# A change to a kernel

A Trainium2 kernel in raw Bass for eight cores. Each change is traced through the code before it is run; then its result is given, and at the end why.

## The inputs

The reference program's inputs, by name, type and shape, before any split over the cores:

~~~text
L0_attn_a_x: float32 [2, 2048, 256]
L0_attn_a_wq: float32 [256, 48]
L0_attn_a_wk: float32 [256, 48]
L0_attn_a_wv: float32 [256, 256]
L0_attn_a_wo: float32 [256, 256]
L0_attn_a_head_dirs: float32 [16, 3]
L0_attn_a_scale: float32 [1]
L0_attn_b_w_qkv: float32 [768, 256]
L0_attn_b_b_qkv: float32 [768]
L0_attn_b_w_out: float32 [256, 256]
L0_attn_b_b_out: float32 [256]
L0_ffn_router_w: float32 [256, 8]
L0_ffn_router_b: float32 [8]
L0_ffn_expert_w: float32 [8, 256, 256]
L0_ffn_expert_b: float32 [8, 256]
~~~

## The kernel

This version passes the check below. Parts that the changes do not touch are left out, as marked.

~~~python
from contextlib import ExitStack
import numpy as np
import concourse.bass as bass
from concourse import mybir
F32 = mybir.dt.float32
BF16 = mybir.dt.bfloat16
ALU = mybir.AluOpType
ACT = mybir.ActivationFunctionType
AX = mybir.AxisListType.X
ds = bass.ds
P = 128
N_CORES = 8
B, T, C, H = 2, 2048, 256, 16
HD = C // H
KC = C // P
NT = T // P
CH = 4
NCH = NT // CH
# ... lines 19 to 23 left out
CHUNK_STEPS = 3
# ... lines 25 to 37 left out
PAIRS = NT // 2
BY_PE = (5, 7, 9, 11, 13, 15)
PSC = 3
# ... lines 41 to 48 left out
def hybrid_kernel(nc, io):
    with ExitStack() as whole:
        def sb(name, shape, dt=F32, ctx=whole):
            return ctx.enter_context(nc.sbuf_tensor(name, shape, dt))
        def ps(name, shape, dt=F32, ctx=whole):
            return ctx.enter_context(nc.psum_tensor(name, shape, dt))
        VO = sb("VO", [P, H, NT, HD])
        STATS = sb("STATS", [P, 2, NT])
        MEAN, RS = STATS[:, 0, :], STATS[:, 1, :]
        identf = sb("identf", [P, P])
        X = sb("X", [P, NT, C])
        own_out = X[:, CH:CH + OWN_TILES, :]
        parts_a = {s: nc.dram_tensor(f"parts_a_{s}", [H, len(A_TERMS), A_D, T], BF16).ap() for s in "qk"}
        parts_b = {s: nc.dram_tensor(f"parts_b_{s}", [H, 3, HD, T], BF16).ap() for s in "qk"}
# ... lines 63 to 65 left out
        def chunk_stats(link, n, scratch):
# ... lines 67 to 70 left out
            link(last)
# ... lines 72 to 74 left out
            link(last)
            nc.vector.tensor_scalar(MEAN[:, ds(n * CH, CH)], meanvar[:, :, 0], 1.0, None, ALU.mult)
            link(nc.vector.tensor_scalar(RS[:, ds(n * CH, CH)], meanvar[:, :, 1], LN_EPS, None, ALU.add))
# ... lines 78 to 80 left out
        def rstd_stage(name):
            with ExitStack() as ctx:
                rooted = ctx.enter_context(nc.semaphore(name + "_rooted"))
                with nc.Block() as block:
# ... lines 85 to 88 left out
                    def _(dve):
                        dve.wait_ge(rooted, 1)
                        nc.vector.reciprocal(RS[:], RS[:])
        def load_stage():
            with ExitStack() as ctx:
# ... lines 94 to 96 left out
                steps = ctx.enter_context(nc.semaphore("ld_steps"))
# ... lines 98 to 223 left out
        def attention_a_stage():
            units1 = [(i, c, min(c + BANK, (i + 1) * P)) for i in range(NT) for c in range(0, (i + 1) * P, BANK)]
            units2 = [(i, max(i * P, c), c + BANK) for i in range(NT) for c in range(0, T, BANK) if c + BANK > i * P]
            n1, n2 = len(units1), len(units2)
            pt_bufs = 4
            with ExitStack() as ctx:
# ... lines 230 to 236 left out
                vst = [sb(f"aa_vst{i}", [P, NT, 32], ctx=ctx) for i in range(2)]
# ... lines 238 to 240 left out
                pmax = sb("aa_pmax", [P, CH, NT], ctx=ctx)
                negmax = sb("aa_negmax", [P, NT], ctx=ctx)
                mrest = sb("aa_mrest", [P, NT], ctx=ctx)
                mparts = sb("aa_mparts", [P, P], BF16, ctx=ctx)
                zeros = sb("aa_zeros", [P, NT], ctx=ctx)
                word = sb("aa_word", [P, 1], ctx=ctx)
                mrow = sb("aa_mrow", [3 * NT, P], BF16, ctx=ctx)
# ... lines 248 to 274 left out
                with nc.Block() as block:
# ... lines 276 to 310 left out
                    def _(dve):
                        link = Linked(dve, clear_steps)
                        for stack in q1 + k1:
                            nc.vector.memset(stack[:].bitcast(mybir.dt.uint32), 0)
                        for v in vst:
                            link(nc.vector.memset(v[:], 0.0))
                            nc.vector.memset(v[:, :, HD], 1.0)
# ... lines 318 to 323 left out
                        def normalise(head):
                            dve.wait_ge(u_turned, head + 1)
                            nc.vector.reciprocal(rsum[:], u_view[:, :, :, HD]).then_inc(summed, 1)
                            dve.wait_ge(summed, head + 1)
                            nc.vector.tensor_tensor(head_out(head), u_view[:, :, :, 0:HD],
                                                    rsum[:].unsqueeze(3).broadcast_to([P, CH, CH, HD]),
# ... lines 330 to 354 left out
                    def _(pool):
# ... lines 356 to 363 left out
                        def copy_values(head, par):
                            src = VO[:, ds(head, 1), :, :].rearrange("p a t d -> p (a t) d")
                            nc.gpsimd.tensor_copy(vst[par][:, :, 0:HD], src).then_inc(v_copied, 1)
                        def split_max(head):
                            pool.wait_ge(max_steps, head * max_links + max_links)
                            pool.wait_ge(m_turned, head)
                            high, mid, low = (mparts[:, i * NT:(i + 1) * NT] for i in range(3))
# ... lines 371 to 379 left out
                        def step(s, par, half):
                            if has_head(s, 1):
                                if not at_first(s):
                                    pool.wait_ge(pv_done, s * NT)
# ... lines 384 to 389 left out
                    def _(act):
                        def copy_acc(head):
                            act.wait_ge(pv_done, head * NT + NT)
                            act.wait_ge(u_turned, head)
                            nc.scalar.activation(u[:], acc[:], ACT.Copy).then_inc(acc_copied, 1)
                        def copy_max_row(head):
                            act.wait_ge(m_turned, head + 1)
                            act.wait_ge(m_in, head * 16)
                            nc.scalar.activation(mrow[:], psM[0:3 * NT, :], ACT.Copy).then_inc(m_row, 1)
                        copy_max_row(0)
                        def step(s, par, half):
                            for n, (i, c0, c1) in enumerate(units2):
# ... lines 402 to 406 left out
                                if not (at_first(s) and i < pt_bufs):
                                    act.wait_ge(pv_done, s * NT + (i + 1 - pt_bufs))
# ... lines 409 to 414 left out
                    def _(pe):
# ... lines 416 to 439 left out
                        def product(head, par, i):
# ... lines 441 to 445 left out
                            for j in range(CH):
                                mm = times_values(acc, j, vst[par][:, i, :], pt[i % pt_bufs][:], i, (i == 0, i == NT - CH + j))
# ... lines 448 to 463 left out
                        def step(s, par, half):
# ... lines 465 to 491 left out
                            for i in range(NT - LAG, NT):
# ... lines 493 to 496 left out
        def out_project_stage(name, w_name, b_name, load_next, n_chunks):
            with ExitStack() as ctx:
# ... lines 499 to 511 left out
                with nc.Block() as block:
# ... lines 513 to 557 left out
                    def _(dve):
# ... lines 559 to 564 left out
                        def back(c):
                            link = Linked(dve, stat_steps, c * (CHUNK_STEPS + (1 if b_name else 0)))
                            x_chunk = X[:, c * CH:(c + 1) * CH, :]
                            if b_name:
                                link(nc.vector.tensor_tensor(x_chunk, x_chunk, bias[:].unsqueeze(1).broadcast_to([P, CH, C]), ALU.add))
# ... lines 570 to 572 left out
                            chunk_stats(link, c, st)
# ... lines 574 to 594 left out
        def ffn_stage(name, weights, n_chunks, stats_after):
            ew, eb, rw, rb, countdown, w_in = weights
            HALF = NE // 2
            with ExitStack() as ctx:
# ... lines 599 to 628 left out
                with nc.Block() as block:
                    @block.scalar
                    def _(act):
# ... lines 632 to 634 left out
                        def chunk(n, par, more):
# ... lines 636 to 639 left out
                            if more:
# ... lines 641 to 645 left out
                    def _(pe):
# ... lines 647 to 663 left out
                        def chunk(n, par, more):
# ... lines 665 to 681 left out
                            for u in range(3, units):
                                if u == 5 and more:
# ... lines 684 to 689 left out
                    def _(dve):
# ... lines 691 to 695 left out
                        def route(n):
                            link = Linked(dve, router_steps, n * router_links)
                            dve.wait_ge(logits_ready, n + 1)
                            link(nc.vector.tensor_tensor(logit[:], psL, over_tokens(rb[:]), ALU.add))
                            link(nc.vector.tensor_reduce(top[:], logit[:], AX, ALU.max))
                            nc.vector.tensor_tensor(logit[:], logit[:], over_experts(top[:]), ALU.subtract).then_inc(shifted, 1)
                            dve.wait_ge(exped, n + 1)
                            link(nc.vector.tensor_reduce(total[:], prob[:], AX, ALU.add))
                            link(nc.vector.reciprocal(total[:], total[:]))
                            link(nc.vector.tensor_tensor(prob[:], prob[:], over_experts(total[:]), ALU.mult))
                            link(nc.vector.tensor_reduce(top[:], prob[:], AX, ALU.max))
                            link(nc.vector.tensor_tensor(hit[:], prob[:], over_experts(top[:]), ALU.is_equal))
                            link(nc.vector.tensor_tensor(hit[:], hit[:], over_tokens(countdown[:]), ALU.mult))
                            link(nc.vector.tensor_reduce(top[:], hit[:], AX, ALU.max))
                            link(nc.vector.tensor_tensor(hit[:], hit[:], over_experts(top[:]), ALU.is_equal))
                            nc.vector.tensor_tensor(gate[:], hit[:], prob[:], ALU.mult).then_inc(gated, 1)
                            dve.wait_ge(gated, n + 1)
                        def chunk(n, more):
                            route(n)
                            link = Linked(dve, x_steps, n * x_links)
                            for u in range(units):
                                t, half = u // 2, u % 2
                                if u == 2:
                                    dve.wait_ge(bias_ready, n + 1)
                                    x_chunk = X[:, ds(n * CH, CH), :]
                                    link(nc.vector.tensor_tensor(x_chunk, psB[:], x_chunk, ALU.add))
                                dve.wait_ge(e_ready, n * units + (u + 1))
                                x_tile = X[:, ds(n * CH + t, 1), :].rearrange("p a n -> p (a n)")
                                for e in range(HALF):
                                    g = half * HALF + e
                                    link(nc.vector.scalar_tensor_tensor(x_tile, psE[u % 2][:, e, :], gate[:, t, g:g + 1],
                                                                        x_tile, ALU.mult, ALU.add))
                                if u == 3 and more:
                                    normalise(n + 1)
                            if stats_after:
                                chunk_stats(link, n, st)
# ... lines 732 to 734 left out
        def project_b_stage():
            with ExitStack() as ctx:
# ... lines 737 to 761 left out
                with nc.Block() as block:
# ... lines 763 to 821 left out
                                        turn_units(back, back % 2)
                                for t in range(CH):
                                    for k in range(KC):
                                        last = nc.tensor.matmul(psV[:, t, :], xnT[:, k, t * P:(t + 1) * P], w[:, k, 2 * C:3 * C],
                                                                start=(k == 0), stop=(k == KC - 1))
                                last.then_inc(v_ready, 1)
                            else:
                                turn_units(back, back % 2)
                        def turn_units(n, par):
                            pe.wait_ge(unit_ready, n + 1)
                            pe.wait_ge(rested, n)
                            for blk in range(HB):
                                for t in range(CH):
                                    last = nc.tensor.transpose(psR[:, blk, t * P:(t + 1) * P], qk[par][:, t, blk * P:(blk + 1) * P], identf[:])
                            last.then_inc(unit_turned, 1)
                        batches(pe, beside)
                    @block.vector
                    def _(dve):
                        dve.wait_ge(w_in, 32)
                        def beside(front, back):
                            if front is not None:
                                n = front
                                dve.wait_ge(turned, n)
                                for t in range(CH):
                                    normalise_tile(xn[:, t, :], n * CH + t).then_inc(normed, 1)
                            if back is not None:
                                m = back
                                unit_vectors(m, qk[back % 2])
                            if front is not None:
                                dve.wait_ge(unit_turned, max(front - 1, 0))
                                for t in range(CH):
                                    dve.wait_ge(qk_ready, n * CH + (t + 1))
                                    nc.vector.tensor_tensor(qk[front % 2][:, t, :], psQK[t % 2][:], bias[:, 0:2 * C], ALU.add).then_inc(qk_taken, 1)
                            if back is not None:
                                dve.wait_ge(high, m + 1)
                                dve.wait_ge(low, m)
                                nc.vector.tensor_tensor(rest[:], psR[:], part[0][:], ALU.subtract).then_inc(rested, 1)
                            if front is not None:
                                dve.wait_ge(v_ready, n + 1)
                                for t in range(CH):
                                    dst = VO[:, :, front * CH + t, :]
                                    nc.vector.tensor_tensor(dst, psV[:, t, :].rearrange("p (h d) -> p h d", h=H),
                                                            bias[:, 2 * C:].rearrange("p (h d) -> p h d", h=H), ALU.add).then_inc(v_taken, 1)
                        def unit_vectors(n, qk):
                            link = Linked(dve, norm_steps, n * 2)
                            dve.wait_ge(squared, n + 1)
                            dve.wait_ge(unit_ready, n)
                            nc.vector.tensor_reduce(norm[:], square[:].rearrange("p t (h d) -> p (t h) d", d=HD), AX, ALU.add).then_inc(summed, 1)
                            dve.wait_ge(rooted, n + 1)
                            link(nc.vector.tensor_scalar(norm[:], norm[:], 1e-12, None, ALU.max))
                            link(nc.vector.reciprocal(norm[:], norm[:]))
                            qk_heads = qk[:].rearrange("p t (h d) -> p (t h) d", d=HD)
                            nc.vector.tensor_tensor(qk_heads, qk_heads, norm[:].unsqueeze(2).broadcast_to([P, CH * 2 * H, HD]),
                                                    ALU.mult).then_inc(unit_ready, 1)
                        batches(dve, beside)
        def attention_b_stage():
            UNIT = 2 * BANK
            per_tile, per_pair = T // UNIT, 2 * T // UNIT
            n_units = NT * per_tile
            q_runs = [(0, 3), (1, 2), (2, 1)]
            k_runs = [3, 2, 1]
            K1 = HD * sum(terms for _, terms in q_runs)
            K2 = K1 + 1
            bank_parts = [(tile, c) for tile in BY_PE for c in range(0, T, BANK)]
            runs = [tiles for p in range(PAIRS) for tiles in [[i for i in (2 * p, 2 * p + 1) if i not in BY_PE]] if tiles]
            run_of = {i: r for r, tiles in enumerate(runs) for i in tiles}
            run_after = {p: [r for r, tiles in enumerate(runs) if tiles[0] // 2 == p] for p in range(PAIRS)}
            n_runs, n_bank_parts = len(runs), len(bank_parts)
            with ExitStack() as ctx:
                def sem(name):
                    return ctx.enter_context(nc.semaphore("ab_" + name))
                f = sb("ab_f", [P, NT, T], ctx=ctx)
                spare = [X[:, NT // 2 + CH * i:NT // 2 + CH * (i + 1), :].rearrange("p t c -> p (t c)").bitcast(BF16) for i in range(2)]
                qs = [sb("ab_qs", [P, T], BF16, ctx=ctx)[:], spare[0]]
                ks = [sb("ab_ks", [P, T], BF16, ctx=ctx)[:], spare[1]]
                neg = sb("ab_neg", [P, NT, T], mybir.dt.uint8, ctx=ctx)
                two = sb("ab_two", [P, P], mybir.dt.uint8, ctx=ctx)
                minus_one = sb("ab_minus_one", [P, P], BF16, ctx=ctx)
                per_right = sb("ab_per_right", [P, P], ctx=ctx)
                vst = sb("ab_vst", [P, NT, 32], ctx=ctx)
                u = sb("ab_u", [P, P], ctx=ctx)
                least = sb("ab_least", [P, OWN_TILES], ctx=ctx)
                rsum = sb("ab_rsum", [P, OWN_TILES], ctx=ctx)
                psC = [ps(f"ab_psC{i}", [P, UNIT], ctx=ctx) for i in range(PSC)]
                psX = ps("ab_psX", [P, BANK], ctx=ctx)
                sums = ps("ab_sums", [P, 4, P], ctx=ctx)
                acc, psT = sums[:, 0, :], sums[:, 1, :]
                ncol, rcol = sums[:, 2, 0:NT], sums[:, 3, 0:NT]
                u_view = psT.rearrange("p (j e) -> p j e", j=OWN_TILES)
                two8 = two[:].bitcast(mybir.dt.float8e4)
                neg8 = neg[:].bitcast(mybir.dt.float8e4)
                cleared, stacks_in = sem("cleared"), [sem("stacks_in0"), sem("stacks_in1")]
                c_ready, c_taken = sem("c_ready"), sem("c_taken")
                neg_ready = sem("neg_ready")
                squared, first_squared = sem("squared"), sem("first_squared")
                rooted, arctaned = sem("rooted"), sem("arctaned")
                halved, part_ready = sem("halved"), sem("part_ready")
                logged, part_logged = sem("logged"), sem("part_logged")
                f_ready = sem("f_ready")
                scale_steps, scaled, pv_done = sem("scale_steps"), sem("scaled"), sem("pv_done")
                acc_copied, u_turned, out_steps = sem("acc_copied"), sem("u_turned"), sem("out_steps")
                n_loads, out_links, scale_links = 16 * (len(q_runs) + len(k_runs)), 4, 2
                def number(head, kind, n):
                    return (2 * head + (kind == "numerators")) * n_units + n
                def place_of(n):
                    return f[:, n // per_tile, n % per_tile * UNIT:(n % per_tile + 1) * UNIT]
                def flat(first, last):
                    return f[:, first:last + 1, :].rearrange("p a t -> p (a t)")
                with nc.Block() as block:
                    @block.sync
                    def _(sp):
                        def load(head):
                            row = 0
                            for part, terms in q_runs:
                                src = parts_b["q"][head:head + 1, part].broadcast_to([terms, HD, T])
                                sp.dma_start(qs[head % 2][row:row + terms * HD, :], src).then_inc(stacks_in[head % 2], 16)
                                row += terms * HD
                            row = 0
                            for terms in k_runs:
                                src = parts_b["k"][head:head + 1, 0:terms].rearrange("a e d t -> (a e d) t")
                                sp.dma_start(ks[head % 2][row:row + terms * HD, :], src).then_inc(stacks_in[head % 2], 16)
                                row += terms * HD
                        sp.wait_ge(cleared, 2)
                        load(0)
                        load(1)
                        for h in range(2, H):
                            sp.wait_ge(c_ready, number(h - 1, "cosines", 0))
                            load(h)
                    @block.tensor
                    def _(pe):
                        def unit(head, kind, n):
                            if number(head, kind, n) >= PSC:
                                before = n - PSC if n >= PSC else max(m for m in range(n_units) if m % PSC == n) - n_units
                                pe.wait_ge(c_taken, number(head, kind, before) + 1)
                            out = psC[n % PSC]
                            i, q0 = n // per_tile, n % per_tile * UNIT
                            rows = K1 if kind == "cosines" else K2
                            for c in range(0, UNIT, BANK):
                                last = nc.tensor.matmul(out[:, c:c + BANK], ks[head % 2][0:rows, i * P:(i + 1) * P],
                                                        qs[head % 2][0:rows, q0 + c:q0 + c + BANK], start=True, stop=kind == "cosines")
                            if kind == "numerators":
                                for c in range(0, UNIT, BANK):
                                    last = nc.tensor.matmul(out[:, c:c + BANK], two8, neg8[:, i, q0 + c:q0 + c + BANK],
                                                            start=False, stop=True)
                            last.then_inc(c_ready, 1)
                        def cosines(head, p, some=range(per_pair)):
                            if p == 0:
                                pe.wait_ge(stacks_in[head % 2], (head // 2 + 1) * n_loads)
                            for m in some:
                                unit(head, "cosines", p * per_pair + m)
                        def numerators(head, p):
                            pe.wait_ge(neg_ready, head * NT + 2 * p + 2)
                            for m in range(per_pair):
                                unit(head, "numerators", p * per_pair + m)
                        def minus_half_angle(head, k):
                            if k >= n_bank_parts:
                                return
                            i, c = bank_parts[k]
                            pe.wait_ge(arctaned, head * PAIRS + i // 2 + 1)
                            pe.wait_ge(part_logged, head * n_bank_parts + k)
                            nc.tensor.matmul(psX[:], per_right[:], f[:, i, c:c + BANK], start=True, stop=False)
                            nc.tensor.matmul(psX[:], minus_one[:], neg8[:, i, c:c + BANK], start=False,
                                             stop=True).then_inc(part_ready, 1)
                        def products(head, p):
                            if p == 0:
                                pe.wait_ge(acc_copied, head)
                            pe.wait_ge(scaled, head * PAIRS + p + 1)
                            for i in (2 * p, 2 * p + 1):
                                for j in range(OWN_TILES):
                                    last = nc.tensor.matmul(sums[32 * j:32 * j + 32, 0, :], vst[:, i, :], f[:, i, j * P:(j + 1) * P],
                                                            start=(i == 0), stop=(i == NT - 1), skip_group_check=True)
                            last.then_inc(pv_done, 1)
                        for p in range(PAIRS):
# ... lines 995 to 1012 stand in the diff
                    @block.vector
                    def _(dve):
                        nc.vector.memset(vst[:], 0.0).then_inc(cleared, 1)
                        dve.wait_ge(cleared, 1)
                        nc.vector.memset(vst[:, :, HD + 1], 1.0)
                        for stack in ks:
                            nc.vector.memset(stack[K1:K1 + 32, :], -1.0)
                        for stack in qs:
                            nc.vector.memset(stack[K1:K1 + 32, :], 1.0)
                        nc.vector.tensor_scalar(minus_one[:], identf[:], -1.0, None, ALU.mult)
                        nc.vector.tensor_scalar(per_right[:], identf[:], 2.0 / float(np.pi), None, ALU.mult)
                        nc.vector.tensor_scalar(two[:], identf[:], TWO8, None, ALU.mult).then_inc(cleared, 1)
                        def clip_cosines(head, p):
                            if head > 0:
                                dve.wait_ge(pv_done, (head - 1) * PAIRS + p + 1)
                            for n in range(p * per_pair, (p + 1) * per_pair):
                                dve.wait_ge(c_ready, number(head, "cosines", n) + 1)
                                nc.vector.tensor_scalar(place_of(n), psC[n % PSC][:], CLIP, -CLIP, ALU.min, ALU.max).then_inc(c_taken, 1)
                        def pair_signs(head, p):
                            dve.wait_ge(c_taken, number(head, "cosines", (p + 1) * per_pair))
                            nc.vector.tensor_scalar(neg[:, 2 * p:2 * p + 2, :], f[:, 2 * p:2 * p + 2, :], 0.0, ONE8,
                                                    ALU.is_lt, ALU.mult).then_inc(neg_ready, 2)
                        def tangents(head, p):
                            dve.wait_ge(rooted, head * PAIRS + p + 1)
                            for n in range(p * per_pair, (p + 1) * per_pair):
                                dve.wait_ge(c_ready, number(head, "numerators", n) + 1)
                                nc.vector.tensor_tensor(place_of(n), psC[n % PSC][:], place_of(n), ALU.mult).then_inc(c_taken, 1)
                        def half_angles(head, run):
                            first, last = runs[run][0], runs[run][-1]
                            dve.wait_ge(arctaned, head * PAIRS + first // 2 + 1)
                            tiles = f[:, first:last + 1, :]
                            nc.vector.scalar_tensor_tensor(tiles, neg[:, first:last + 1, :], float(np.pi) / 2 / ONE8, tiles,
                                                           ALU.mult, ALU.subtract).then_inc(halved, 1)
                        def scale_values(head, p):
                            tiles = slice(2 * p, 2 * p + 2)
                            link = Linked(dve, scale_steps, (head * PAIRS + p) * scale_links)
                            dve.wait_ge(f_ready, head * NT + 2 * p + 2)
                            link(nc.vector.reciprocal(rcol[:, tiles], ncol[:, tiles]))
                            link(nc.vector.tensor_copy(vst[:, tiles, HD], rcol[:, tiles]))
                            nc.vector.tensor_tensor(vst[:, tiles, 0:HD], VO[:, head, tiles, :],
                                                    rcol[:, tiles].unsqueeze(2).broadcast_to([P, 2, HD]), ALU.mult).then_inc(scaled, 1)
                        def copy_sums(head):
                            dve.wait_ge(pv_done, (head + 1) * PAIRS)
                            dve.wait_ge(u_turned, head)
                            nc.vector.tensor_copy(u[:], acc).then_inc(acc_copied, 1)
                        def normalise(head):
                            link = Linked(dve, out_steps, head * out_links)
                            dve.wait_ge(u_turned, head + 1)
                            link(nc.vector.tensor_scalar(least[:], u_view[:, :, HD + 1], 1e-12, None, ALU.mult))
                            link(nc.vector.tensor_tensor(rsum[:], u_view[:, :, HD], least[:], ALU.max))
                            link(nc.vector.reciprocal(rsum[:], rsum[:]))
                            link(nc.vector.tensor_tensor(own_out[:, :, head * HD:(head + 1) * HD], u_view[:, :, 0:HD],
                                                         rsum[:].unsqueeze(2).broadcast_to([P, OWN_TILES, HD]), ALU.mult))
                        for p in range(PAIRS):
                            clip_cosines(0, p)
                            pair_signs(0, p)
                        for h in range(H):
                            more = h + 1 < H
                            for p in range(PAIRS):
                                tangents(h, p)
                                if p == 0 and h > 0:
                                    normalise(h - 1)
                            for run in range(n_runs):
                                half_angles(h, run)
                            for p in range(PAIRS):
                                scale_values(h, p)
                                if more:
                                    if p > 0:
                                        pair_signs(h + 1, p - 1)
                                    clip_cosines(h + 1, p)
                            copy_sums(h)
                            if more:
                                pair_signs(h + 1, PAIRS - 1)
                        normalise(H - 1)
                    @block.gpsimd
                    def _(pool):
                        for h in range(1, H):
                            for p in range(PAIRS):
                                pool.wait_ge(neg_ready, h * NT + 2 * p + 2)
                                nc.gpsimd.tensor_tensor(flat(2 * p, 2 * p + 1), flat(2 * p, 2 * p + 1), flat(2 * p, 2 * p + 1),
                                                        ALU.mult).then_inc(squared, 2)
                    @block.scalar
                    def _(act):
                        def root_pair(head, p):
                            pair = flat(2 * p, 2 * p + 1)
                            if head > 0:
                                act.wait_ge(squared, (head - 1) * NT + 2 * p + 2)
                            else:
                                act.wait_ge(neg_ready, 2 * p + 2)
                                nc.scalar.activation(pair, pair, ACT.Square).then_inc(first_squared, 1)
                                act.wait_ge(first_squared, p + 1)
                            nc.scalar.activation(pair, pair, ACT.Abs_reciprocal_sqrt, bias=1.0, scale=-1.0).then_inc(rooted, 1)
                        def log_run(head, run):
                            tiles = flat(runs[run][0], runs[run][-1])
                            act.wait_ge(halved, head * n_runs + run + 1)
                            nc.scalar.activation(tiles, tiles, ACT.Ln, bias=1.0, scale=2.0).then_inc(logged, 1)
                        def log_part(head, k):
                            if k >= n_bank_parts:
                                return
                            i, c = bank_parts[k]
                            act.wait_ge(part_ready, head * n_bank_parts + k + 1)
                            nc.scalar.activation(f[:, i, c:c + BANK], psX[:], ACT.Ln, bias=1.0,
                                                 scale=-float(np.pi)).then_inc(part_logged, 1)
                        def power(head, i):
                            if i in BY_PE:
                                act.wait_ge(part_logged, head * n_bank_parts + (BY_PE.index(i) + 1) * T // BANK)
                            else:
                                act.wait_ge(logged, head * n_runs + run_of[i] + 1)
                            nc.scalar.activation(f[:, i, :], f[:, i, :], ACT.Exp, scale=POWER,
                                                 accum_out=ncol[:, i:i + 1]).then_inc(f_ready, 1)
                        for h in range(H):
                            for p in range(PAIRS):
                                root_pair(h, p)
                            for p in range(PAIRS):
                                act.wait_ge(c_taken, number(h, "numerators", (p + 1) * per_pair))
                                nc.scalar.activation(flat(2 * p, 2 * p + 1), flat(2 * p, 2 * p + 1), ACT.Arctan).then_inc(arctaned, 1)
                            nc.scalar.preload_act_table_set("natural_log_exp_and_others")
                            for run in run_after[0]:
                                log_run(h, run)
                            log_part(h, 0)
                            for p in range(PAIRS):
                                power(h, 2 * p)
                                log_part(h, 3 * p + 1)
                                if p == PAIRS - 1:
                                    log_part(h, 3 * p + 2)
                                power(h, 2 * p + 1)
                                if p < PAIRS - 1:
# ... lines 1140 to 1143 left out
        def own_first_stage():
            with ExitStack() as ctx:
# ... lines 1146 to 1149 left out
                steps = ctx.enter_context(nc.semaphore("of_steps"))
                with nc.Block() as block:
# ... lines 1152 to 1155 left out
                    def _(dve):
# ... lines 1157 to 1159 left out
                        link = Linked(dve, steps)
                        nc.vector.tensor_copy(kept_stats[:], first_stats)
                        link(nc.vector.tensor_copy(kept[:].rearrange("p t n -> p (t n)"), first))
                        dve.wait_ge(own_in, 16)
                        for c in range(1, NCH):
# ... lines 1165 to 1167 left out
                            link(nc.vector.copy_predicated(first, mine.broadcast_to([P, CW * C // P]), rows))
                            nc.vector.copy_predicated(stats, mine.unsqueeze(2).broadcast_to([P, 2, CH]), kept_stats[:])
                            link(nc.vector.copy_predicated(rows, mine.broadcast_to([P, CW * C // P]), kept[:].rearrange("p t n -> p (t n)")))
# ... lines 1171 to 1222 left out
    for core in range(N_CORES):
# ... lines 1224 to 1241 left out
~~~

## The check

Each version is built for the chip and then run in the instruction-level simulator with its race detector on. The run must end, and the outputs must be finite and agree with the reference within bounds. A version can fail by a data race, a semaphore race, a deadlock, NaN or inf, wrong values, a read of memory that it has not written, or a refusal by the build. The simulator fills memory that was never written with NaN and refuses most reads of bytes that still belong to an earlier tile.

## Change 1, to the kernel above

~~~diff
--- before.py
+++ after.py
@@ -995,18 +995,24 @@
                             cosines(0, p)
                         for h in range(H):
                             more = h + 1 < H
+                            def next_cosines(p, some):
+                                if more and p < PAIRS:
+                                    cosines(h + 1, p, some)
                             for p in range(PAIRS):
                                 numerators(h, p)
                             minus_half_angle(h, 0)
+                            minus_half_angle(h, 1)
+                            next_cosines(0, [0])
+                            minus_half_angle(h, 2)
+                            next_cosines(0, [1, 2])
                             for p in range(PAIRS):
-                                minus_half_angle(h, 3 * p + 1)
-                                if more:
-                                    cosines(h + 1, p, range(PSC))
-                                minus_half_angle(h, 3 * p + 2)
+                                minus_half_angle(h, 3 * p + 3)
                                 products(h, p)
-                                minus_half_angle(h, 3 * p + 3)
-                                if more:
-                                    cosines(h + 1, p, range(PSC, per_pair))
+                                minus_half_angle(h, 3 * p + 4)
+                                next_cosines(p, [3])
+                                next_cosines(p + 1, [0])
+                                minus_half_angle(h, 3 * p + 5)
+                                next_cosines(p + 1, [1, 2])
                             pe.wait_ge(acc_copied, h + 1)
                             pe.wait_ge(out_steps, h * out_links)
                             nc.tensor.transpose(psT, u[:], identf[:]).then_inc(u_turned, 1)
~~~

### Trace

1. The diff, in order.
 - New helper `next_cosines(p, some)`: guards `cosines(h + 1, p, some)` with `more and p < PAIRS`. It touches `psC`, `c_ready`, `c_taken` and `stacks_in`.
 - Before the pair loop: `minus_half_angle(h, 1)`, unit 0 of the next head, `minus_half_angle(h, 2)` and units 1, 2 are added. They touch `psX`, `part_ready` and `part_logged`.
 - In the pair loop: half-angle indices become 3p+3 before `products(h, p)`, and 3p+4 and 3p+5 after it. Cosine units become 3 of pair p, then 0, 1, 2 of pair p+1. `products` writes the `sums` bank.
 - The tail (`acc_copied`, `out_steps`, transpose) stays.

2. Coverage. UNIT is two banks of 512, so `per_tile`=2, `per_pair`=4, `n_units`=32, PAIRS=8. `BY_PE` has 6 tiles of 4 banks, so `n_bank_parts`=24. The new indices are 0, 1, 2, then 3..26; `if k >= n_bank_parts: return` drops 24, 25, 26. Each of 0..23 runs once, in order. Cosine units: 0, 1, 2 before the loop; trip p gives 4p+3, 4p+4, 4p+5, 4p+6; trip 7 gives 31 only. All 32 run in the order that `c_ready` counts.

3. Can the earlier cosines overrun `psC`? Unit 0 has `before`=30-32=-2, so it waits for numerator 30 to be taken; units 1 and 2 wait for 31 and 29. Unit 4p+3 waits for cosine 4p taken, which `clip_cosines(h+1, p)` does after `pv_done` reaches 8h+p+1; `products(h, p)` is already issued. Units 4p+4 to 4p+6 wait for 4p+1 to 4p+3, all issued earlier and clipped in the same pass. The wait in `unit` closes it.

4. Are the stacks there? `cosines` at p == 0 waits for `stacks_in`. For head h+1 the loader needs `c_ready` at 64h, which the finished heads 0..h-1 supply. Both calls with p=0 repeat the same monotone wait.

5. Could PE, ACT and DVE lock up? Part k waits `part_logged` at 24h+k.
 - Printed ACT order of parts and powers is `log_part` 0, then per pair `power(2p)`, `log_part(3p+1)`, in the last pair also `log_part(3p+2)`, `power(2p+1)`, then, in the pairs before the last, lines 1140 to 1143, which are left out. The cumulative counts need parts 3p+2 and 3p+3 to be logged there: the next printed part is 3p+4, and the PE issues part 3p+4 only after `part_logged` shows 3p+3.
 - Trip 0: part 3 waits for part 2 logged, after `power(1)`; `products(0)` waits `scaled`, which needs `power(1)`.
 - Middle, p=3: part 12 waits for part 11 logged, after `power(7)`. Tile 7 needs 8 parts, and parts 0..10 are logged before it.
 - Last: tile 15 needs 24 parts. Part 23 is issued in trip 6 after `clip_cosines(h+1, 6)`, which needs only `products(h, 6)`. No cycle.

6. Does any part read `neg` or `f` after the next head overwrites them? All parts of tile 2q+1 are logged before `power(h, 2q+1)`, which precedes `scale_values(h, q)`. The overwriting `clip_cosines(h+1, q)` and `pair_signs(h+1, q)` come later on DVE. `psX` reuse closes with the `part_logged` wait.

7. What else did the old position of part 3p+3 order? PSUM placement: `sums` is [P, 4, P] fp32, 512 x 4 = 2048 bytes, exactly one bank. It holds `acc`, `psT`, `ncol` and `rcol`. Three engines use it: PE in `products`, ACT through `accum_out=ncol[:, i:i + 1]`, and DVE reading `ncol` and writing `rcol` in `scale_values`. The Trainium skill's page "PSUM — Partial Sum Buffer" says that two different engines on one bank and quadrant collide even at disjoint columns, and that semaphores should guard by bank and quadrant rather than address.

8. Old chain at p=0: DVE `scale_values(h, 0)` increments `scaled`; PE runs `products(h, 0)`; PE then issues part 3, whose matmul increments `part_ready`; ACT `log_part(h, 3)` waits for it; then ACT runs `power(h, 2)`, which writes `ncol[:, 2:3]`. The skill's TensorE page states that matmuls start and complete in program order, so part 3's increment implied that the products were complete. Thus the `ncol` write of `power(2)` came after both the DVE and the PE accesses of pair 0.

9. New chain at h=0, p=0: PE issues part 3 before `products(h, 0)`. Part 3 waits only for `arctaned` and for `part_logged` at 3. After `power(1)`, ACT logs parts 2 and 3 and enters `power(h, 2)`. Its own wait is `logged` for the run of tile 2, fed by `half_angles`, all of which DVE issues before any `scale_values`. So `power(2)` waits neither for `scaled` nor for `pv_done` of pair 0.

10. Meanwhile `scale_values(0)` is released by `f_ready` at 2 from `power(1)`: `reciprocal(rcol[:, tiles], ncol[:, tiles])`, a copy, then a multiply reading `rcol`. After it, `products(0)` writes `sums[32 * j:32 * j + 32, 0, :]` on all four quadrants. Does something else stop ACT? The first possible stop is `log_part(4)`, whose part is now after `products(0)`, but it follows `power(2)` on ACT. The `accum_out` of `power(2)` is therefore unordered against both.

11. A middle trip, p=3: part 12 precedes `products(3)`, `power(8)` is released by part 12, and `scale_values(3)` and `products(3)` stand free beside it. Trip 6 repeats this with part 21 and `power(14)`. In trip 7 no later power of that head exists. Values would be right by address, since column 2p+2 is neither tile of pair p; the conflict is one of banks.

12. Remaining: the transpose into `psT` keeps its `acc_copied` and `out_steps` waits, and `cosines` takes the new lists in its `some` parameter. No new operand or shape appears.

13. Forecast: no deadlock and no missing unit follows from the counts. The moved part 3p+3 removes the only path that put pair p's DVE and PE accesses to the `sums` bank before `power(2p+2)` writes `ncol` in that bank. It is met first in head 0 at pair 0, with `power(0, 2)` against `scale_values(0, 0)` and `products(0, 0)`. The race detector should report an unordered PSUM bank conflict.

Verdict before the run: it fails with a data race (chance of passing: 12 in 100).

### Result

The version failed with a data race.

~~~text
PsumBankConflict: PSUM bank conflict (core 0): Activation WRITE(ab_sums) and the earlier DVE WRITE(ab_sums) both use PSUM bank 7, partitions 0-31, and nothing orders them: the earlier instruction is DVE instruction #1316 and engine Activation is only synchronized with DVE instructions through #1309.
Prior Instruction I-17749 : DVE Reciprocal wait:S[ab_f_ready]>=2 out=[dt.float32@ab_sums_set+384:[[512, 128], [1, 2]]] in=[dt.float32@ab_sums_set+256:[[512, 128], [1, 2]]]  update:S[ab_scale_steps]++1
Current Instruction I-21658 : ACT Activation wait:S[ab_logged]>=2 out=[dt.float32@ab_f_set+4096:[[32768, 128], [1, 2048]], dt.float32@ab_sums_set+258:[[512, 128], [1, 1]]] in=[dt.float32@ab_f_set+4096:[[32768, 128], [1, 2048]], 0, -3.2, 0] func=ActivationFunctionType.Exp  update:S[ab_f_ready]++1
~~~

## Trying a fix

Steps 9 and 10 found it: the Activation writing column 258 is `power(0, 2)`; DVE #1316 is the `rcol` reciprocal of `scale_values(0, 0)`, beyond #1309, in bank 7. Even-tile `power` must wait for the previous pair's products; this retains the early part order, with no PSUM bank spare.

~~~diff
--- before.py
+++ after.py
@@ -1121,4 +1121,6 @@
                                                  scale=-float(np.pi)).then_inc(part_logged, 1)
                         def power(head, i):
+                            if i % 2 == 0:
+                                act.wait_ge(pv_done, head * PAIRS + i // 2)
                             if i in BY_PE:
                                 act.wait_ge(part_logged, head * n_bank_parts + (BY_PE.index(i) + 1) * T // BANK)
~~~

For tile 2p+2 the count is 8h+p+1, raised by the last matmul of `products(h, p)`, itself behind `scaled`; both rival accesses are therefore complete. Products p need `power(2p+1)` and an earlier part 3p+3, which needs part 3p+2 logged, likely in the left-out ACT lines before the new wait. No cycle appears, and no space is added. The main risk is that left-out order or another hidden bank conflict. Chance of passing: 90 in 100.

The patched version passed the check.

The patched version passed, which confirms the added order and is consistent with the left-out ACT order that the forecast called likely; it was not run on a chip. The patch cures the fault and gives up the overlap of `power(h, 2p+2)` with `scale_values(h, p)` and `products(h, p)`. Putting `products(h, p)` back before part 3p+3 would also restore the order, through `part_ready`, but would take back the early place of that part.

## Why change 1 failed

The rule is the PSUM page's: between engines, order goes by bank and quadrant, not by address. Before the change, `products(h, p)` stood ahead of part 3p+3 on PE, so `part_ready` carried that order to ACT. On a chip, accesses that met in time would raise an error even at disjoint columns, and colliding ScalarE or VectorE writes are mostly dropped, unless they collide only with a read (not run).

The trace in hindsight. The forecast was right, and steps 7 to 10 decided it. The second collision named, `products(0, 0)` against `power(0, 2)`, was not reported; in the patched version the wait on `pv_done` orders that pair too.

Step 5 is false in one phrase, "which needs only `products(h, 6)`": `clip_cosines(h + 1, 6)` also waits for `c_ready` of units 24 to 27, and sits behind `scale_values(h, 6)` on DVE. The no-cycle finding survives. Step 4 miscounts with "Both calls with p=0": there are three, `[0]` and `[1, 2]` before the loop and `[3]` in trip 0, and all three repeat the same wait, so its conclusion stands.

The place of `log_part(3)` in steps 5, 8 and 9 is inferred, since ACT's lines there are left out; the reported conflict and the pass of the patched version fit it.

To carry over. When a matmul whose semaphore feeds another engine is moved ahead of other PE work, list every access in the same PSUM bank that its increment used to order, even where the columns are disjoint.
